# A change to a kernel

A Trainium2 kernel in raw Bass. Each change is traced through the code before it is run; then its result is given, and at the end why.

## The inputs

From the reference program:

~~~python
kernel_name = 'mk_seq_postln_d1_jaxref_r4_96e495'
~~~

The reference program's inputs, by name, type and shape:

~~~text
L0_attn_hidden_states: float32 [8, 512, 256]
L0_attn_w_qkv: float32 [1024, 256]
L0_attn_w_gated: float32 [512, 256]
L0_attn_w_proj: float32 [256, 512]
L0_attn_decay: float32 [8]
L0_ffn_gate_w: float32 [8, 256]
L0_ffn_fc1_w: float32 [8, 1024, 256]
L0_ffn_fc1_b: float32 [8, 1, 1024]
L0_ffn_fc2_w: float32 [8, 1024, 256]
L0_ffn_fc2_b: float32 [8, 1, 256]
~~~

## The kernel

This version passes the check below. Parts that the changes do not touch are left out, as marked.

~~~python
from contextlib import ExitStack
import numpy as np
import concourse.bass as bass
from concourse import mybir
from concourse.alu_op_type import AluOpType as ALU
F32 = mybir.dt.float32
F32R = mybir.dt.float32r
BF16 = mybir.dt.bfloat16
I32 = mybir.dt.int32
U32 = mybir.dt.uint32
ACT = mybir.ActivationFunctionType
AX = mybir.AxisListType.X
P = 128
B, T, D = 8, 512, 256
NH, DK, DV = 8, 32, 64
VD = NH * DV
NC = T // P
N = B * T
TILES = N // P
KD = D // P
E, H, TOPK = 8, 1024, 2
CAP = TOPK * N // E
SLOTS = E * CAP
HB = H // P
UT = 512
UM = UT // P
UNITS = SLOTS // UT
EPS = 1e-5
SKIP = 65536.0
LASTLAG = 3
def need(eng, sem, value):
    if not isinstance(value, int) or value > 0:
        eng.wait_ge(sem, value)
def hold(eng, sem, value, held):
    if not isinstance(value, int) or value > 0:
        eng.wait_ge(sem, value)
        eng.sem_inc(held, 1)
class Chunk:
    def __init__(self, b, c, lag=0):
        self.c = (c - lag) % NC
        self.b = b + (c - lag) // NC
        self.n = self.b * NC + self.c
        self.live = not isinstance(self.n, int) or 0 <= self.n < TILES
        self.par = self.c % 2
    def uses(self):
        return self.b * (NC // 2) + self.c // 2
def steps(eng, step):
    for b in range(2):
        for c in range(NC):
            step(b, c)
    with eng.Fori(2, B - 1) as b:
        for c in range(NC):
            step(b, c)
    for c in range(NC):
# ... lines 55 to 61 stand in the diff
        def sem(name):
            return top.enter_context(nc.semaphore(name))
        def sb(name, shape, dt=F32, ctx=top):
            return ctx.enter_context(nc.sbuf_tensor(name, shape, dt))
        decay_rows = dram("decay_rows", [NH, 512])
        x1_rows = dram("x1_rows", [N, D])
        acc_rows = dram("acc_rows", [N + CAP, D])
        slot_ids = dram("slot_ids", [TOPK * SLOTS, 2])
        count = sb("count", [P, TOPK * E])
        const = sb("const", [P, consts.shape[1]])
        landing = sb("landing", [P, KD * H + HB * D])
        w1_raw = landing[:, 0:KD * H].rearrange("p (k n) -> p k n", k=KD)
        w2_raw = landing[:, KD * H:].rearrange("p (k n) -> p k n", k=HB)
        expert_in = sem("expert_in")
        act_held, dve_held, pool_held = (sem(f"{x}_held") for x in ("act", "dve", "pool"))
        ident = const[:, 0:128]
        iota8 = const[:, 256:272].rearrange("p (j e) -> p j e", e=E)
        sign2 = const[:, 272:274]
        off2 = const[:, 274:276]
        token0 = const[:, 276:284].rearrange("p (c j) -> p c j", j=2)
        slot_no = const[:, 284:348].rearrange("p (e k) -> p e k", e=E)
# ... lines 83 to 89 stand in the diff
    ident, iota8, sign2, off2, token0 = (v[k] for k in ("ident", "iota8", "sign2", "off2", "token0"))
    before = const[:, 128:256]
    with ExitStack() as ctx:
        def sb(name, shape, dt=F32):
            return ctx.enter_context(nc.sbuf_tensor(name, shape, dt))
        def psum(name, shape):
            return ctx.enter_context(nc.psum_tensor(name, shape, F32))
        W3 = 2 * D + 2 * VD
        w_hi, w_lo = (sb(f"w_{x}", [P, KD, W3], F32R) for x in ("hi", "lo"))
        wp_hi, wp_lo = (sb(f"wp_{x}", [P, VD // P, D + E], F32R) for x in ("hi", "lo"))
        w_raw = raw[:, 0:KD * W3].rearrange("p (k n) -> p k n", k=KD)
        wp_raw = raw[:, KD * W3:KD * W3 + VD * 2].rearrange("p (k n) -> p k n", n=D)
        gw = sb("gw", [P, KD, E])
        gw_mid = sb("gw_mid", [P, KD, E])
        gx_hi, gx_lo = (sb(f"gx_{x}", [P, KD, E], F32R) for x in ("hi", "lo"))
        mean_of = sb("mean_of", [P, P])
        cos_t = sb("cos_t", [P, NC, 2 * D])
        sin_t = sb("sin_t", [P, NC, 2 * D])
        drow = sb("drow", [NH, 512])
        dpow = sb("dpow", [NH, 8])
        fade = sb("fade", [P, NH, P])
        fade_q = sb("fade_q", [P, 2, P])
        fade_k = fade[:, :, P - 1:P]
        fade_c = fade_q[:, :, P - 1]
        vmean = sb("vmean", [P, KD, NH])
        half_neg = sb("half_neg", [P, NH])
        before_b = sb("before_b", [P, P], BF16)
        ones_b = sb("ones_b", [P, P], BF16)
        token = sb("token", [P, NC, TOPK, 2])
        blank = sb("blank", [P, 2 * P])
        xt_raw = sb("xt_raw", [P, NC, KD, P])
        xt_hi, xt_lo = (sb(f"xt_{x}", [P, NC, KD, P], F32R) for x in ("hi", "lo"))
        x_tok = sb("x_tok", [P, NC, D])
        rot_a = sb("rot_a", [P, 2 * D])
        rot_b = sb("rot_b", [P, 2 * D])
        qk = sb("qk", [P, 2, 2 * D])
        k_fade = sb("k_fade", [P, 2, D])
        qk_t = sb("qk_t", [P, 2, 4, P])
        q_fade = sb("q_fade", [P, 2, 2, P])
        v_pad = sb("v_pad", [P, 2, NH, P])
        probs = sb("probs", [P, 2, NH, P])
        gate = sb("gate", [P, 2, VD])
        state = sb("state", [P, 2, 2, 4 * DV])
        state_c = sb("state_c", [P, 2, 2, DV])
        square = sb("square", [P, VD])
        ssum = sb("ssum", [P, 2, NH])
        svar = sb("svar", [P, NH])
        srstd = sb("srstd", [P, 2, NH])
        normed = sb("normed", [P, VD])
        gated = sb("gated", [P, 2, VD])
        gt_hi, gt_lo = (sb(f"gt_{x}", [P, VD // P, P], F32R) for x in ("hi", "lo"))
        z = sb("z", [P, 2, D])
        zstat = sb("zstat", [P, 2, 6])
        zmean = sb("zmean", [P, 2, 2])
        zvar = sb("zvar", [P, 1])
        zrstd = sb("zrstd", [P, 2, 1])
        zshift = sb("zshift", [P, 2, 1])
        x1 = sb("x1", [P, 2, D])
        best = sb("best", [P, 8])
        besti = sb("besti", [P, 8], U32)
        limit = sb("limit", [P, TOPK * E])
        hot = sb("hot", [P, 2, TOPK * E], BF16)
        place = sb("place", [P, TOPK * E])
        over = sb("over", [P, TOPK * E])
        slot_f = sb("slot_f", [P, 2])
        slot = sb("slot", [P, 2, 2], I32)
        ps_qk = psum("ps_qk", [P, 512])
        ps_t = psum("ps_t", [P, 512])
        ps_mix = psum("ps_mix", [P, 2048])
        ps_g, ps_v = ps_mix[:, 1024:1536], ps_mix[:, 1536:2048]
# ... lines 160 to 169 stand in the diff
        spread_set setup_step qk_sum kfade_done svar_done srstd_done zvar_done zrstd_done zshift_done state_c_done
        slot_done token_set spare_set""".split()
        s = {k: sem(k) for k in names}
        w_in, w_hi_done, w_lo_done = ([sem(f"{x}{j}") for j in range(4)] for x in ("w_in", "w_hi_done", "w_lo_done"))
        rope_in = [sem(f"rope_in{c}") for c in range(NC)]
        xt_in = [sem(f"xt_in{c}") for c in range(NC)]
        xk_in = [sem(f"xk_in{c}") for c in range(NC)]
        x1_saved = [sem(f"x1_saved{c}") for c in range(2)]
        ids_sent = [sem(f"ids_sent{c}") for c in range(NC)]
        col = [slice(512 * j, 512 * j + 512) for j in range(3)]
        parts = [(w_raw[:, :, c], w_hi[:, :, c], w_lo[:, :, c]) for c in col]
        parts.append((wp_raw, wp_hi[:, :, 0:D], wp_lo[:, :, 0:D]))
        wp_rows = probs[:, 1, :, :].rearrange("p h t -> p (h t)").rearrange("p (k n) -> p k n", k=KD)
        block = ctx.enter_context(nc.Block())
        @block.sync
        def _(sp):
            def load_columns(m):
                need(sp, s["xlo_done"], m.n - NC + 1)
                sp.dma_start(xt_raw[:, m.c], xT[:, :, bass.ds(m.n * P, P)]).then_inc(xt_in[m.c], 16)
            def load_rows(m):
                need(sp, s["z_done"], m.n - NC + 1)
                sp.dma_start(x_tok[:, m.c, :], xk[bass.ds(m.n * P, P), :]).then_inc(xk_in[m.c], 16)
            def load_rope(c):
                for t, row in ((cos_t, 0), (sin_t, 1)):
                    sp.dma_start(t[:, c, :], rope[row][:, c, :]).then_inc(rope_in[c], 16)
            sp.dma_start(dpow[:, 0:1], decay).then_inc(s["decay_in"], 16)
            load_columns(Chunk(0, 0))
            for j in (0, 1, 2):
                sp.dma_start(w_raw[:, :, col[j]], wT[:, :, col[j]]).then_inc(w_in[j], 16)
            sp.dma_start(const[:, :], consts).then_inc(s["const_in"], 16)
            sp.dma_start(gw[:, :, :], gwT).then_inc(s["gw_in"], 16)
            load_rope(0)
# ... lines 202 to 208 stand in the diff
            sp.dma_start(probs[:, 0], bass.AP(rows, 257, [[1, P], [512, NH], [1, P]])).then_inc(s["fades_in"], 16)
            for j in range(4):
                sp.dma_start(fade_q[DK * j:DK * j + DK, :, :],
                             bass.AP(rows, 512 * j + 128, [[0, DK], [2048, 2], [1, P]])).then_inc(s["fades_in"], 16)
            for c in range(2, NC):
                load_columns(Chunk(0, c))
            for c in range(1, NC):
                load_rope(c)
            for c in range(NC):
                load_rows(Chunk(0, c))
            sp.wait_ge(s["zero_set"], 2)
            for j in range(TOPK):
                half = slot_ids[j * SLOTS:(j + 1) * SLOTS, :].rearrange("(p c) o -> p (c o)", p=P)
                sp.dma_start(half, blank[:, 0:SLOTS * 2 // P]).then_inc(s["ids_set"], 16)
            for j in range(0, CAP, P):
                sp.dma_start(acc_rows[N + j:N + j + P, :], blank[:, :]).then_inc(s["spare_set"], 16)
            def step(b, c):
                m = Chunk(b + 1, c)
                if m.live and Chunk(b, c).live:
                    load_columns(m)
                m = Chunk(b, c, 2)
                if m.live:
                    sp.wait_ge(s["x1_done"], m.n + 1)
                    sp.dma_start(acc_rows[bass.ds(m.n * P, P), :], x1[:, m.par, :]).then_inc(x1_saved[m.par], 16)
                    sp.dma_start(x1_rows[bass.ds(m.n * P, P), :], x1[:, m.par, :]).then_inc(x1_saved[m.par], 16)
                    m = Chunk(m.b + 1, m.c)
                    if m.live:
                        load_rows(m)
# ... lines 237 to 242 stand in the diff
            for k in range(2):
                sp.wait_ge(x1_saved[k], 32 * TILES // 2)
            sp.wait_ge(v["expert_in"], 32)
            sp.wait_ge(s["spare_set"], 16 * CAP // P)
        @block.scalar
        def _(act):
            def split_x(m):
                act.wait_ge(xt_in[m.c], (m.b + 1) * 16)
                need(act, s["y_done"], m.n - NC + 1)
                act.activation(xt_hi[:, m.c], xt_raw[:, m.c], ACT.Copy).then_inc(s["xhi_done"], 1)
            def split_weights(j):
# ... lines 254 to 259 stand in the diff
            act.wait_ge(s["centred"], 1)
            split_weights(1)
            split_x(Chunk(0, 1))
            act.wait_ge(s["small_set"], 3)
            def step(b, c):
                m = Chunk(b, c, 3)
                if m.live:
                    act.wait_ge(s["zshift_done"], m.n + 1)
                    need(act, x1_saved[m.par], m.uses() * 32)
                    act.activation(x1[:, m.par, :], z[:, m.par, :], ACT.Identity, bias=zshift[:, m.par, :],
                                   scale=zrstd[:, m.par, :]).then_inc(s["x1_done"], 1)
                m = Chunk(b, c, 1)
                if m.live:
                    act.wait_ge(s["o_done"], m.n + 1)
                    need(act, s["ssum_done"], m.n)
                    act.activation(square[:, :], ps_o[:, :], ACT.Square, scale=DV ** -0.5).then_inc(s["square_done"], 1)
                m = Chunk(b, c)
                if m.live:
                    act.wait_ge(s["g_done"], m.n + 1)
                    need(act, s["gated_done"], m.n - 1)
                    act.activation(gate[:, m.par, :], ps_g, ACT.Silu).then_inc(s["gate_done"], 1)
                    act.wait_ge(s["v_done"], m.n + 1)
                    need(act, s["o_done"], m.n - 1)
                    vv = v_pad[:, m.par].rearrange("p (a two) (f c) -> p a (two f) c", two=2, c=DV)
                    act.activation(vv[:, :, ::3, :], ps_v.rearrange("p (a f c) -> p a f c", f=2, c=DV), ACT.Copy)\
                       .then_inc(s["v_out"], 1)
                    act.wait_ge(s["t_done"], m.n + 1)
                    need(act, s["s_done"], m.n - 1)
                    need(act, s["qfade_done"], m.b * (NC - 1) + max(m.c - 2, 0))
                    act.activation(qk_t[:, m.par].rearrange("p i t -> p (i t)"), ps_t[:, :], ACT.Copy)\
                       .then_inc(s["t_out"], 1)
                    if isinstance(m.n, int) and m.n == 0:
                        split_x(Chunk(0, 2))
                        split_x(Chunk(0, 3))
# ... lines 294 to 302 stand in the diff
                    need(act, s["y_done"], m.n)
                    act.activation(gt_hi[:, :, :].rearrange("p k t -> p (k t)"), ps_t[:, :], ACT.Copy)\
                       .then_inc(s["ghi_done"], 1)
                m = Chunk(b + 1, c, 2)
                if m.live and Chunk(b, c, 2).live:
                    split_x(m)
                m = Chunk(b, c)
                if m.live and m.c < NC - 1:
                    act.wait_ge(s["state_c_done"], m.b * (NC - 1) + m.c + 1)
                    need(act, s["o_done"], m.n)
                    for j in range(4):
# ... lines 314 to 319 stand in the diff
            def weights_ready(m, j):
                if isinstance(m.n, int) and m.n == 0:
                    pe.wait_ge(w_hi_done[j], 1)
                    pe.wait_ge(w_lo_done[j], 1)
            def three(out_, a_hi, a_lo, b_hi, b_lo, last, first=True):
                pe.matmul(out_, a_hi, b_hi, start=first, stop=False, skip_group_check=True)
                pe.matmul(out_, a_hi, b_lo, start=False, stop=False, skip_group_check=True)
                return pe.matmul(out_, a_lo, b_hi, start=False, stop=last, skip_group_check=True)
            def project(out_, m, col):
                for k in range(KD):
# ... lines 330 to 338 stand in the diff
                    weights_ready(m0, 0)
                    project(ps_qk[:, :], m0, 0).then_inc(s["qk_done"], 1)
                if m1.live:
                    need(pe, s["normed_done"], m1.n)
                    need(pe, s["state_c_done"], m1.b * (NC - 1) + min(m1.c + 1, NC - 1))
                    pe.wait_ge(s["probs_done"], m1.n + 1)
                    pe.wait_ge(s["v_out"], m1.n + 1)
                    for h in range(NH):
                        pair = h // 2
                        o = pe.matmul(ps_o[:, P * pair:P * pair + P], probs[:, m1.par, h, :], v_pad[:, m1.par, h, :],
                                      start=h == 0, stop=(m1.c == 0 and h == NH - 1), skip_group_check=True)
                    if m1.c > 0:
                        pe.wait_ge(s["qfade_done"], m1.b * (NC - 1) + m1.c)
                        pe.wait_ge(s["state_done"], m1.b * (NC - 1) + m1.c)
                        for g in range(2):
                            o = pe.matmul(ps_o[:, 256 * g:256 * g + 256], q_fade[:, m1.par, g, :], state[:, m1.par, g, :],
                                          start=False, stop=g == 1, skip_group_check=True)
                    o.then_inc(s["o_done"], 1)
                if m0.live:
                    need(pe, s["gate_done"], m0.n)
                    need(pe, s["probs_done"], m0.n)
                    weights_ready(m0, 2)
                    project(ps_g, m0, 2 * D + VD).then_inc(s["g_done"], 1)
                if m0.live:
                    need(pe, s["v_out"], m0.n)
                    weights_ready(m0, 1)
                    if isinstance(m0.n, int) and m0.n == 0:
                        for k in ("const_in", "gw_in"):
                            pe.wait_ge(s[k], 16)
                        pe.wait_ge(s["small_set"], 3)
                        pe.wait_ge(s["fixed"], 1)
                        for k in range(KD):
                            o = pe.matmul(ps_y[:, 480:480 + E], mean_of[:, :], gw[:, k, :], start=k == 0, stop=k == KD - 1)
                        o.then_inc(s["gm_done"], 1)
                    project(ps_v, m0, 2 * D).then_inc(s["v_done"], 1)
                    pe.wait_ge(s["qk_sum"], m0.n + 1)
                    need(pe, s["glo_done"], m0.n - 1)
                    need(pe, s["t_out"], m0.n)
                    for i in range(4):
                        o = pe.transpose(ps_t[:, P * i:P * i + P], qk[:, m0.par, P * i:P * i + P], ident)
                    o.then_inc(s["t_done"], 1)
                if m3.live:
                    pe.wait_ge(s["hot_done"], m3.n + 1)
                    if m0.live:
                        pe.wait_ge(s["rotated"], 2 * m0.n + 2)
                    else:
                        pe.wait_ge(s["count_done"], m3.n)
                    pe.matmul(ps_qk[:, 0:16], before_b[:, :], hot[:, m3.par, :], start=True, stop=True)
                    pe.matmul(ps_qk[:, 16:32], ones_b[:, :], hot[:, m3.par, :], start=True, stop=True).then_inc(s["c_done"], 1)
                if m2.live:
                    pe.wait_ge(s["glo_done"], m2.n + 1)
                    need(pe, s["z_done"], m2.n)
                    need(pe, s["besti_done"], m2.n)
                    weights_ready(m2, 3)
                    if isinstance(m2.n, int) and m2.n == 0:
                        pe.wait_ge(s["mixed_hi"], 2)
                        pe.wait_ge(s["mixed_lo"], 2)
                    for k in range(VD // P):
                        three(ps_y[:, 0:D + E], gt_hi[:, k, :], gt_lo[:, k, :], wp_hi[:, k, :], wp_lo[:, k, :],
                              False, k == 0)
                    for k in range(KD):
                        o = three(ps_y[:, D:D + E], xt_hi[:, m2.c, k, :], xt_lo[:, m2.c, k, :], gx_hi[:, k, :],
                                  gx_lo[:, k, :], k == KD - 1, False)
                    o.then_inc(s["y_done"], 1)
                if m0.live:
                    pe.wait_ge(s["t_out"], m0.n + 1)
                    pe.wait_ge(s["v_out"], m0.n + 1)
                    pe.wait_ge(s["gate_done"], m0.n + 1)
                    for g in range(2):
                        for j in range(4):
                            r = slice(DK * j, DK * j + DK)
                            o = pe.matmul(ps_s[:, j, P * g:P * g + P], qk_t[r, m0.par, 2 + g, :], qk_t[r, m0.par, g, :],
                                          start=True, stop=True)
                    o.then_inc(s["s_done"], 1)
                if m0.live and m0.c < NC - 1:
                    pe.wait_ge(s["kfade_done"], m0.b * (NC - 1) + m0.c + 1)
                    if m1.live:
                        pe.wait_ge(s["normed_done"], m1.n + 1)
                    for g in range(2):
                        for j in range(4):
                            h = 4 * g + j
                            o = pe.matmul(ps_o[DK * j:DK * j + DK, DV * g:DV * g + DV],
                                          k_fade[:, m0.par, DK * h:DK * h + DK],
# ... lines 422 to 429 stand in the diff
                                          start=k == 0, stop=k == KD - 1)
                    o.then_inc(s["gp_done"], 1)
                if m1.live:
                    pe.wait_ge(s["gated_done"], m1.n + 1)
                    if m0.live:
                        pe.wait_ge(s["t_out"], m0.n + 1)
                    for i in range(4):
                        o = pe.transpose(ps_t[:, P * i:P * i + P], gated[:, m1.par, P * i:P * i + P], ident)
                    o.then_inc(s["n_done"], 1)
            steps(pe, step)
        @block.vector
        def _(dve):
            def split_x(m):
                dve.wait_ge(s["xhi_done"], m.n + 1)
                dve.tensor_tensor(xt_lo[:, m.c], xt_raw[:, m.c], xt_hi[:, m.c].bitcast(F32), ALU.subtract)\
                   .then_inc(s["xlo_done"], 1)
            passed = [0]
            def chain(instruction):
                instruction.then_inc(s["setup_step"], 1)
                passed[0] += 1
                dve.wait_ge(s["setup_step"], passed[0])
            chain(dve.memset(drow[:, :], 0.0))
            chain(dve.memset(drow[:, 127:128], 1.0))
            dve.wait_ge(s["decay_in"], 16)
            for i in range(7):
                chain(dve.tensor_tensor(dpow[:, i + 1:i + 2], dpow[:, i:i + 1], dpow[:, i:i + 1], ALU.mult))
            for i in range(7):
                w = 1 << i
                chain(dve.tensor_scalar(drow[:, 127 + w:127 + 2 * w], drow[:, 127:127 + w], dpow[:, i:i + 1],
                                             None, ALU.mult))
            chain(dve.tensor_copy(drow[:, 255:256], dpow[:, 7:8]))
            dve.tensor_copy(drow[:, 256:512], drow[:, 0:256][:, ::-1]).then_inc(s["drow_ready"], 1)
            dve.memset(mean_of[:, :], 1.0 / D).then_inc(s["small_set"], 1)
            dve.memset(ones_b[:, :], 1.0)
            def split_weights(j):
                raw, high, low = parts[j]
                dve.wait_ge(w_hi_done[j], 1)
                dve.tensor_tensor(low, raw, high.bitcast(F32), ALU.subtract).then_inc(w_lo_done[j], 1)
            split_x(Chunk(0, 0))
            split_weights(0)
            dve.wait_ge(w_in[1], 16)
            wv = [w_raw[:, k, 2 * D:2 * D + VD].rearrange("p (h c) -> p h c", h=NH) for k in range(KD)]
            for k in range(KD):
                chain(dve.tensor_reduce(vmean[:, k, :], wv[k], AX, ALU.add))
            chain(dve.tensor_scalar(vmean[:, :, :], vmean[:, :, :], 1.0 / DV, None, ALU.mult))
            for k in range(KD):
                o = dve.tensor_tensor(wv[k], wv[k], vmean[:, k, :].unsqueeze(2).to_broadcast([P, NH, DV]), ALU.subtract)
            o.then_inc(s["centred"], 1)
            dve.wait_ge(s["const_in"], 16)
            dve.tensor_copy(before_b[:, :], before).then_inc(s["fixed"], 1)
            chain(dve.tensor_scalar(count[:, 0:E], iota8[:, 0, :], float(CAP), None, ALU.mult))
            chain(dve.tensor_scalar(count[:, E:2 * E], iota8[:, 1, :], -float(CAP), -float(SLOTS + CAP - 1), ALU.mult,
                                    ALU.add))
            chain(dve.tensor_scalar(limit[:, :], count[:, :], float(CAP), None, ALU.add))
            dve.wait_ge(s["centred"], 1)
            split_weights(1)
            dve.wait_ge(s["small_set"], 3)
            def step(b, c):
                m0, m1, m2, m3 = (Chunk(b, c, lag) for lag in range(4))
                if m2.live:
                    dve.wait_ge(s["ghi_done"], m2.n + 1)
                    dve.tensor_tensor(gt_lo[:, :, :].rearrange("p k t -> p (k t)"), ps_t[:, :],
                                      gt_hi[:, :, :].bitcast(F32).rearrange("p k t -> p (k t)"), ALU.subtract)\
                       .then_inc(s["glo_done"], 1)
                if m0.live:
                    dve.wait_ge(s["qk_done"], m0.n + 1)
                    need(dve, s["qk_sum"], m0.n)
                    if isinstance(b, int) and b == 0:
                        dve.wait_ge(rope_in[m0.c], 32)
                    dve.tensor_tensor(rot_a[:, :], ps_qk[:, :], cos_t[:, m0.c, :], ALU.mult).then_inc(s["rotated"], 1)
                    pairs = [t.rearrange("p (f two) -> p f two", two=2)
                             for t in (rot_b[:, :], ps_qk[:, :], sin_t[:, m0.c, :])]
                    dve.tensor_tensor(pairs[0], pairs[1][:, :, ::-1], pairs[2], ALU.mult).then_inc(s["rotated"], 1)
                if isinstance(m0.n, int) and m0.n == 0:
                    split_x(Chunk(0, 1))
                    dve.wait_ge(s["fades_in"], 16 * 5)
                    dve.tensor_copy(fade[:, :, :], probs[:, 0, :, ::-1]).then_inc(s["fade_set"], 1)
                    dve.wait_ge(s["fade_set"], 1)
                    dve.wait_ge(s["gm_done"], 1)
                    dve.tensor_tensor(gw_mid[:, :, :], gw[:, :, :], ps_y[:, 480:480 + E].unsqueeze(1).to_broadcast([P, KD, E]),
                                      ALU.subtract).then_inc(s["gw_centred"], 1)
                if isinstance(m0.n, int) and m0.n == 1:
# ... lines 512 to 517 stand in the diff
                    split_x(Chunk(0, 2))
                    split_x(Chunk(0, 3))
                if m1.live:
                    dve.wait_ge(s["square_done"], m1.n + 1)
                    need(dve, s["svar_done"], m1.n - 1)
                    dve.tensor_reduce(ssum[:, m1.par, :], square[:, :].rearrange("p (h c) -> p h c", h=NH), AX, ALU.add)\
                       .then_inc(s["ssum_done"], 1)
                if m1.live:
                    dve.wait_ge(s["srstd_done"], m1.n + 1)
                    need(dve, s["gated_done"], m1.n)
                    dve.tensor_tensor(normed[:, :].rearrange("p (h c) -> p h c", h=NH),
                                      ps_o[:, :].rearrange("p (h c) -> p h c", h=NH),
                                      srstd[:, m1.par, :].unsqueeze(2).to_broadcast([P, NH, DV]), ALU.mult)\
                       .then_inc(s["normed_done"], 1)
                    dve.wait_ge(s["normed_done"], m1.n + 1)
                    dve.wait_ge(s["gate_done"], m1.n + 1)
                    need(dve, s["n_done"], m1.n - 1)
                    dve.tensor_tensor(gated[:, m1.par, :], normed[:, :], gate[:, m1.par, :], ALU.mult)\
                       .then_inc(s["gated_done"], 1)
                if m3.live:
                    dve.wait_ge(s["c_done"], m3.n + 1)
                    need(dve, s["count_done"], m3.n)
                    dve.tensor_tensor(place[:, :], ps_qk[:, 0:16], count[:, :], ALU.add).then_inc(s["place_sum"], 1)
                    dve.wait_ge(s["place_sum"], m3.n + 1)
                    dve.tensor_tensor(count[:, :], ps_qk[:, 16:32], count[:, :], ALU.add).then_inc(s["count_done"], 1)
                if m2.live:
                    dve.wait_ge(s["y_done"], m2.n + 1)
                    dve.wait_ge(xk_in[m2.c], (m2.b + 1) * 16)
                    need(dve, s["x1_done"], m2.n - 1)
                    dve.tensor_tensor(z[:, m2.par, :], ps_y[:, 0:D], x_tok[:, m2.c, :], ALU.add)\
                       .then_inc(s["z_done"], 1)
                    dve.wait_ge(s["z_done"], m2.n + 1)
                    dve.bn_stats(zstat[:, m2.par, :], z[:, m2.par, :]).then_inc(s["zstat_done"], 1)
                    hold(dve, s["zstat_done"], m2.n + 1, v["dve_held"])
                    dve.bn_aggr(zmean[:, m2.par, :], zstat[:, m2.par, :]).then_inc(s["zmean_done"], 1)
                if m0.live:
                    dve.wait_ge(s["s_done"], m0.n + 1)
                    need(dve, s["o_done"], m0.n - 1)
                    by_row = [a.rearrange("p (g j) t -> p j g t", g=2) for a in (probs[:, m0.par], fade[:, :, :])]
                    dve.tensor_tensor(by_row[0], ps_s[:, :, 0:2 * P].rearrange("p j (g t) -> p j g t", g=2), by_row[1],
                                      ALU.mult).then_inc(s["probs_done"], 1)
                if m0.live and m0.c < NC - 1:
                    dve.wait_ge(s["u_done"], m0.b * (NC - 1) + m0.c + 1)
# ... lines 561 to 570 left out
                if m2.live:
                    dve.max(best[:, :], ps_y[:, D:D + E]).then_inc(s["best_done"], 1)
# ... lines 573 to 577 left out
                    dve.max_index(besti[:, :], best[:, :], ps_y[:, D:D + E]).then_inc(s["besti_done"], 1)
# ... lines 579 to 583 left out
                    need(dve, s["c_done"], m2.n - 1)
# ... lines 585 to 603 left out
        def _(pool):
# ... lines 605 to 608 left out
            pool.wait_ge(s["const_in"], 16)
# ... lines 610 to 616 left out
            def split_x(m):
                pool.wait_ge(s["xhi_done"], m.n + 1)
                pool.tensor_tensor(xt_lo[:, m.c], xt_raw[:, m.c], xt_hi[:, m.c].bitcast(F32), ALU.subtract)\
                    .then_inc(s["xlo_done"], 1)
            def rotated_sum(m):
                need(pool, s["t_done"], m.n - 1)
# ... lines 623 to 632 left out
            rotated_sum(Chunk(0, 0))
            def step(b, c):
                m0, m1, m2, m3 = (Chunk(b, c, lag) for lag in range(4))
# ... lines 636 to 642 left out
                if m0.live and m0.c < NC - 1:
                    if isinstance(m0.n, int) and m0.n == 0:
                        pool.wait_ge(s["fade_set"], 1)
                    need(pool, s["u_done"], m0.b * (NC - 1) + max(m0.c - 1, 0))
# ... lines 647 to 658 left out
                if m0.live and m0.c > 0:
                    pool.wait_ge(s["t_out"], m0.n + 1)
                    need(pool, s["o_done"], m0.n - 1)
                    pool.tensor_tensor(q_fade[:, m0.par], qk_t[:, m0.par, 0:2, :], fade_q[:, :, :], ALU.mult)\
                        .then_inc(s["qfade_done"], 1)
                if m3.live and Chunk(b + 1, c, 3).live:
                    split_x(Chunk(b + 1, c, 3))
                if isinstance(m0.n, int) and m0.n == 0:
                    split_weights(3)
                    pool.wait_ge(s["zero_set"], 3)
                    pool.wait_ge(s["ids_set"], 16 * TOPK)
                if Chunk(b, c, 4).live:
                    scatter_ids(Chunk(b, c, 4))
# ... lines 672 to 675 left out
                if Chunk(b, c, -1).live:
                    rotated_sum(Chunk(b, c, -1))
            steps(pool, step)
            scatter_ids(Chunk(B - 1, NC - 1))
            for k in range(NC):
                pool.wait_ge(ids_sent[k], 32 * B)
def phase_two(nc, sem, v):
    w1T, b1, w2, b2, out = (v[k] for k in ("w1T", "b1", "w2", "b2", "out"))
    x1_rows, slot_ids, acc_rows, count = (v[k] for k in ("x1_rows", "slot_ids", "acc_rows", "count"))
    w1_raw, w2_raw, expert_in = (v[k] for k in ("w1_raw", "w2_raw", "expert_in"))
    ident, slot_no, iota8 = (v[k] for k in ("ident", "slot_no", "iota8"))
# ... lines 687 to 694 left out
    with ExitStack() as ctx:
# ... lines 696 to 769 left out
        def _(sp):
            sp.dma_start(ids[:, :], slot_ids.rearrange("(c p) o -> c (p o)", p=P)).then_inc(s["ids_in"], 16)
            sp.dma_start(b1_all[:, :, :], b1).then_inc(s["bias_in"], 16)
            sp.dma_start(b2_all[:, :, :], bass.AP(b2.tensor, 0, [[0, P], [D, E], [1, D]])).then_inc(s["bias_in"], 16)
            with sp.Fori(1, E) as e:
                sp.wait_ge(s["wlo_done"], e * HB)
                sp.dma_start(w1_raw, w1T[bass.ds(e, 1)].rearrange("a p k n -> (a p) k n")).then_inc(expert_in, 16)
                sp.dma_start(w2_raw, w2[bass.ds(e, 1)].rearrange("a p k n -> (a p) k n")).then_inc(expert_in, 16)
# ... lines 778 to 789 left out
        def _(act):
            def weights(e, par, piece):
# ... lines 792 to 794 left out
                act.activation(w1_hi[:, par, :, c], w1_raw[:, :, c], ACT.Copy)
                act.activation(w2_hi[:, par, piece, :], w2_raw[:, piece, :], ACT.Copy).then_inc(s["whi_done"], 1)
            def turned(u, par):
                need(act, s["fc1_done"], (u - 1) * HB)
                for k in range(KD):
                    act.wait_ge(s["turned"], KD * u + k + 1)
                    act.activation(xg_hi[:, par, k, :], ps_x[:, UT * k:UT * k + UT], ACT.Copy).then_inc(s["xhi"], 1)
            def relu(e, u, k):
# ... lines 803 to 805 left out
                late = isinstance(u, int) and u >= EARLY
# ... lines 807 to 850 left out
        def _(pe):
# ... lines 852 to 855 left out
            def turn(u, par, nth):
                pe.wait_ge(gathered[par], 16 * UM * nth)
                need(pe, s["xlo"], KD * u)
                for k in range(KD):
                    for m in range(UM):
                        o = pe.transpose(ps_x[:, UT * k + P * m:UT * k + P * m + P], rows_in[:, par, m, P * k:P * k + P],
                                         ident)
# ... lines 863 to 889 left out
            for o in range(2):
                t = pe.transpose(ps_h[0][:, P * o:P * o + P], pairs_in[:, o, :], ident)
# ... lines 892 to 908 left out
        def _(dve):
# ... lines 910 to 920 left out
            def split(u, k):
                g = u * HB + k
                dve.wait_ge(s["relu_done"], g + 1)
                if not (isinstance(u, int) and u >= EARLY):
# ... lines 925 to 1134 left out
def _tables():
    f = np.float32
    pos = np.arange(T, dtype=f)
    freq = f(1) / (10000.0 ** (np.arange(D // 2) / (D // 2))).astype(f)
    phase = (pos[:, None] * freq[None, :]).astype(np.float64)
    width = ((np.arange(0, D, 2) + 0.4 * D) / (1.4 * D)).astype(f).astype(np.float64)
    grow = width[None, :] ** (pos[:, None].astype(np.float64) / 512.0)
    rope = np.zeros((2, T, 2, D), np.float64)
    for i, scale in enumerate((grow * DK ** -0.5, 1.0 / grow)):
        rope[0, :, i, :] = np.repeat(np.cos(phase) * scale, 2, axis=1)
        rope[1, :, i, 0::2] = -np.sin(phase) * scale
        rope[1, :, i, 1::2] = np.sin(phase) * scale
    rope = rope.reshape(2, NC, P, 2 * D).transpose(0, 2, 1, 3).astype(f)
    p = np.arange(P)
    token = [[[j * N + c * P - T for j in range(TOPK)] for c in range(NC)]]
    parts = [
        np.eye(P),
        (p[:, None] < p[None, :]),
        np.tile(np.arange(E), (P, TOPK)),
        np.tile([1, -1], (P, 1)),
        np.tile([0, SLOTS + CAP - 1], (P, 1)),
        (np.array(token) + p[:, None, None]).reshape(P, NC * TOPK),
        np.tile(np.arange(CAP // P) * P, (P, E)) + p[:, None],
    ]
    return np.ascontiguousarray(rope), np.concatenate(parts, axis=1).astype(f)
def kernel(**inputs):
    import numpy as _np
    import concourse.bacc as _bacc
    from concourse import mybir as _mybir
    from concourse.bass_utils import run_bass_kernel_spmd as _run
    x, w_qkv, w_gated, w_proj, decay, gate_w, w1, b1, w2, b2 = (
        _np.asarray(inputs[k]) for k in (
            "L0_attn_hidden_states", "L0_attn_w_qkv", "L0_attn_w_gated", "L0_attn_w_proj", "L0_attn_decay",
            "L0_ffn_gate_w", "L0_ffn_fc1_w", "L0_ffn_fc1_b", "L0_ffn_fc2_w", "L0_ffn_fc2_b"))
    rows = x.reshape(N, D)
    rope, consts = _tables()
    arrays = {
        "xT": rows.T.reshape(KD, P, N).transpose(1, 0, 2),
# ... lines 1173 to 1179 stand in the diff
        "b1": b1.reshape(E, HB, P).transpose(2, 0, 1),
        "w2": w2.reshape(E, HB, P, D).transpose(0, 2, 1, 3),
        "b2": b2.reshape(E, D),
        "rope": rope,
        "consts": consts,
    }
    arrays = {f"in_{k}": _np.ascontiguousarray(a) for k, a in arrays.items()}
    nc = _bacc.Bacc("TRN2", target_bir_lowering=False, num_devices=1)
    args = [nc.dram_tensor(k, a.shape, _mybir.dt.from_np(a.dtype), kind="ExternalInput").ap() for k, a in arrays.items()]
    args.append(nc.dram_tensor("out_0", (N, D), F32, kind="ExternalOutput").ap())
    moe_layer(nc, *args)
    r = _run(nc, [arrays], core_ids=[0])
    return r.results[0]["out_0"].reshape(B, T, D)
~~~

## The check

Each version is built for the chip and then run in the instruction-level simulator with its race detector on. The run must end, and the outputs must be finite and agree with the reference within bounds. A version can fail by a data race, a semaphore race, a deadlock, NaN or inf, wrong values, a read of memory that it has not written, or a refusal by the build. The simulator fills memory that was never written with NaN and refuses most reads of bytes that still belong to an earlier tile.

## Change 1, to the kernel above

~~~diff
--- before.py
+++ after.py
@@ -55,7 +55,7 @@
         step(B - 1, c)
     for c in range(LASTLAG):
         step(B, c)
-def moe_layer(nc, xT, xk, wT, wpT, wp, decay, gwT, w1T, b1, w2, b2, rope, consts, out):
+def moe_layer(nc, xT, xk, wT, wpT, decay, gwT, w1T, b1, w2, b2, rope, consts, out):
     with ExitStack() as top:
         def dram(name, shape, dt=F32):
             return nc.dram_tensor(name, shape, dt, kind="Internal").ap()
@@ -83,7 +83,7 @@
         phase_one(nc, sem, locals())
         phase_two(nc, sem, locals())
 def phase_one(nc, sem, v):
-    xT, xk, wT, wpT, wp, decay, gwT = (v[k] for k in ("xT", "xk", "wT", "wpT", "wp", "decay", "gwT"))
+    xT, xk, wT, wpT, decay, gwT = (v[k] for k in ("xT", "xk", "wT", "wpT", "decay", "gwT"))
     rope, consts = v["rope"], v["consts"]
     decay_rows, x1_rows, slot_ids, acc_rows = (v[k] for k in ("decay_rows", "x1_rows", "slot_ids", "acc_rows"))
     count, const, raw = (v[k] for k in ("count", "const", "landing"))
@@ -160,10 +160,10 @@
         ps_s = ps_mix[:, :].rearrange("p (j c) -> p j c", j=4)
         ps_o = psum("ps_o", [P, 512])
         ps_y = psum("ps_y", [P, 512])
-        names = """const_in decay_in wp_in drow_out fades_in fade_set gw_in ids_set
+        names = """const_in decay_in drow_out fades_in fade_set gw_in ids_set
         centred drow_ready fixed small_set zero_set
-        qk_done v_done g_done t_done s_done o_done u_done n_done y_done c_done gm_done gp_done
-        xhi_done v_out gate_done t_out square_done ghi_done mixed_hi
+        qk_done v_done g_done t_done s_done o_done u_done n_done y_done c_done gm_done gp_done wpt_done
+        xhi_done v_out gate_done t_out square_done ghi_done mixed_hi wpt_out
         xlo_done rotated qfade_done probs_done state_done ssum_done normed_done gated_done glo_done z_done
         zstat_done zmean_done x1_done best_done gw_centred mixed_lo besti_done hot_done place_sum over_set place_over place_mul
         place_done count_done
@@ -202,7 +202,6 @@
             sp.wait_ge(s["drow_ready"], 1)
             sp.dma_start(decay_rows, drow[:, :]).then_inc(s["drow_out"], 16)
             sp.dma_start(wp_raw, wpT).then_inc(w_in[3], 16)
-            sp.dma_start(wp_rows, wp).then_inc(s["wp_in"], 16)
             load_columns(Chunk(0, 1))
             sp.wait_ge(s["drow_out"], 16)
             rows = decay_rows.tensor
@@ -237,6 +236,7 @@
                 if isinstance(b, int) and b == 1 and c == 0:
                     for j in range(4):
                         sp.wait_ge(w_lo_done[j], 1)
+                    sp.wait_ge(s["gp_done"], 1)
                     sp.dma_start(v["w1_raw"], v["w1T"][0]).then_inc(v["expert_in"], 16)
                     sp.dma_start(v["w2_raw"], v["w2"][0]).then_inc(v["expert_in"], 16)
             steps(sp, step)
@@ -254,6 +254,9 @@
                 act.wait_ge(w_in[j], 16)
                 raw, high, _ = parts[j]
                 act.activation(high, raw, ACT.Copy).then_inc(w_hi_done[j], 1)
+            def proj_out(k):
+                act.wait_ge(s["wpt_done"], k + 1)
+                act.activation(wp_rows[:, k, :], ps_y[:, :], ACT.Copy).then_inc(s["wpt_out"], 1)
             split_x(Chunk(0, 0))
             split_weights(0)
             split_weights(2)
@@ -294,9 +297,9 @@
                         split_weights(3)
                         act.wait_ge(s["gw_centred"], 1)
                         act.activation(gx_hi[:, :, :], gw_mid[:, :, :], ACT.Copy).then_inc(s["mixed_hi"], 1)
-                        act.wait_ge(s["gp_done"], 1)
-                        act.activation(wp_hi[:, :, D:D + E], ps_y[:, 0:4 * E].rearrange("p (k e) -> p k e", e=E), ACT.Copy)\
-                           .then_inc(s["mixed_hi"], 1)
+                        proj_out(0)
+                    if isinstance(m.n, int) and m.n == 1:
+                        proj_out(1)
                 m = Chunk(b, c, 1)
                 if m.live:
                     act.wait_ge(s["n_done"], m.n + 1)
@@ -314,6 +317,10 @@
                         r = slice(DK * j, DK * j + DK)
                         o = act.activation(state[r, 1 - m.par, :, DV * j:DV * j + DV], state_c[r, 1 - m.par, :, :], ACT.Copy)
                     o.then_inc(s["state_done"], 1)
+                if isinstance(m.n, int) and m.n == 1:
+                    act.wait_ge(s["gp_done"], 1)
+                    act.activation(wp_hi[:, :, D:D + E], ps_y[:, 0:4 * E].rearrange("p (k e) -> p k e", e=E), ACT.Copy)\
+                       .then_inc(s["mixed_hi"], 1)
             steps(act, step)
         @block.tensor
         def _(pe):
@@ -330,9 +337,17 @@
                     o = three(out_, xt_hi[:, m.c, k, :], xt_lo[:, m.c, k, :], w_hi[:, k, col:col + 512],
                               w_lo[:, k, col:col + 512], k == KD - 1, k == 0)
                 return o
+            def turn_proj(k):
+                pe.wait_ge(w_in[3], 16)
+                for i in range(VD // P):
+                    o = pe.transpose(ps_y[:, P * i:P * i + P], wp_raw[:, i, P * k:P * k + P], ident)
+                o.then_inc(s["wpt_done"], 1)
             def step(b, c):
                 m0, m1, m2, m3 = (Chunk(b, c, lag) for lag in range(4))
                 if m0.live:
+                    if isinstance(m0.n, int) and m0.n == 1:
+                        pe.wait_ge(s["wpt_out"], 1)
+                        turn_proj(1)
                     pe.wait_ge(s["xlo_done"], m0.n + 1)
                     need(pe, s["rotated"], 2 * m0.n)
                     need(pe, s["count_done"], m0.n - 3)
@@ -422,8 +437,10 @@
                                           v_pad[:, m0.par, h, DV * (h % 2):DV * (h % 2) + DV], start=True, stop=True)
                     o.then_inc(s["u_done"], 1)
                 if isinstance(m0.n, int) and m0.n == 0:
-                    pe.wait_ge(s["wp_in"], 16)
                     pe.wait_ge(s["gw_centred"], 1)
+                    turn_proj(0)
+                if isinstance(m0.n, int) and m0.n == 1:
+                    pe.wait_ge(s["wpt_out"], 2)
                     for i in range(VD // P):
                         for k in range(KD):
                             o = pe.matmul(ps_y[:, E * i:E * i + E], wp_rows[:, k, P * i:P * i + P], gw_mid[:, k, :],
@@ -512,6 +529,7 @@
                     dve.wait_ge(s["mixed_hi"], 1)
                     dve.tensor_tensor(gx_lo[:, :, :], gw_mid[:, :, :], gx_hi[:, :, :].bitcast(F32), ALU.subtract)\
                        .then_inc(s["mixed_lo"], 1)
+                if isinstance(m0.n, int) and m0.n == 2:
                     dve.wait_ge(s["mixed_hi"], 2)
                     dve.tensor_tensor(wp_lo[:, :, D:D + E], ps_y[:, 0:4 * E].rearrange("p (k e) -> p k e", e=E),
                                       wp_hi[:, :, D:D + E].bitcast(F32), ALU.subtract).then_inc(s["mixed_lo"], 1)
@@ -1173,7 +1191,6 @@
         "xk": rows,
         "wT": _np.concatenate([w_qkv, w_gated], axis=0).T.reshape(KD, P, -1).transpose(1, 0, 2),
         "wpT": w_proj.T.reshape(VD // P, P, D).transpose(1, 0, 2),
-        "wp": w_proj.reshape(KD, P, VD).transpose(1, 0, 2),
         "decay": decay.reshape(NH, 1),
         "gwT": gate_w.T.reshape(KD, P, E).transpose(1, 0, 2),
         "w1T": w1.transpose(0, 2, 1).reshape(E, KD, P, H).transpose(0, 2, 1, 3),
~~~

### Trace

1. Hunks in order.
 - `moe_layer` and `phase_one` lose `wp`, and `arrays` loses `"wp"`, so the positional arguments stay matched.
 - Names: `wp_in` goes, `wpt_done` and `wpt_out` come.
 - SP: the load of `wp_rows` goes. A wait on `gp_done` is added before the w1 load into `landing`.
 - ACT: `proj_out(k)` copies `ps_y` [128,512] to `wp_rows[:, k, :]`, k=0 in chunk 0 and k=1 in chunk 1. The `wp_hi[:, :, D:]` copy moves to the end of step n==1.
 - PE: `turn_proj(k)` makes four transposes of `wp_raw` into `ps_y`, k=0 at the end of step 0 and k=1 at the start of step 1. The gate-product matmuls move from the end of step 0 to the end of step 1.
 - DVE: the `wp_lo[:, :, D:]` subtract moves from n==1 to n==2.

2. Are the new transposes legal and filled? `wp_raw[:, i, P*k:P*k+P]` is [128,128] fp32 in SBUF, and the output is 128 fp32 columns, so four fill 512 columns, one 2 KiB bank. `wp_raw` is loaded by `w_in[3]`, on which `turn_proj` waits. `ident` lies in `const`, and PE waited on `const_in` in step 0, before `gm_done`. The ScalarE copy from PSUM to fp32 SBUF is legal. Values: `wp_raw[p,i,d]` is w_proj[d, i*128+p]; transposed, row q and column i*128+p hold w_proj[k*128+q, i*128+p], which is what the removed `wp` array held. This agrees.

3. Is `ps_y` handed over cleanly? Step 0: `gm_done` gives columns 480:488, DVE reads them and posts `gw_centred`; PE waits on `gw_centred` before `turn_proj(0)`. ACT waits for `wpt_done` 1, copies, and posts `wpt_out` 1. PE at step 1 waits on `wpt_out` 1, then `turn_proj(1)`. ACT copies after `wpt_done` 2 and posts `wpt_out` 2; PE waits on 2 before the product. ACT and then DVE read columns 0:32, and PE's first `ps_y` write of chunk 0 in step 2 waits for `mixed_lo` 2. Every handover of the bank has its wait.

4. Can this cycle? ACT step 0 blocks on `wpt_done` 1, which PE posts at the end of step 0, needing `gw_centred`. DVE posts that after `fades_in` and `gm_done`, neither needing `proj_out(0)`. PE step 1 needs `wpt_out` 1, which ACT posts in step 0. ACT step 1 `proj_out(1)` needs `wpt_done` 2 from the start of PE step 1. The later `n_done` 1 wait in ACT comes after it, and PE posts `n_done` after the product. The final ACT wait on `gp_done` is met in step 1, and DVE's `mixed_hi` 2 in step 2 follows. No cycle appears in the printed lines.

5. Is `landing` safe against the w1 load? PE reads `wp_raw` in `turn_proj(1)`, before the product in PE order, and SP waits on `gp_done` 1. This is closed by the added line.

6. Who owns the bytes of `wp_rows`? The unchanged line is `wp_rows = probs[:, 1, :, :].rearrange(...)`. It is parity 1 of `probs`: 8 heads × 128 = 1024 floats = 2 × 512. `wp_rows[:,0]` is heads 0 to 3, `wp_rows[:,1]` heads 4 to 7. DVE's other writer is `dve.tensor_tensor(by_row[0], ...)` into `probs[:, m0.par]`. At n=0 it is `probs[:, 0]`, harmless. At n=1 it is `probs[:, 1]`, all eight heads.

7. What held that write back before the change? Formerly the product ran at the end of step 0, and DVE at n==1 waited `mixed_hi` 2, which followed `gp_done`, before its `probs[:, 1]` write. The second wait has moved to n==2, so at n==1 only `mixed_hi` 1 remains, which ACT posts for `gx_hi`, before `proj_out(0)`.

8. Which waits stand before DVE's write at n=1? They are `s_done` 2 and `need(o_done, 0)`, which is no wait. Earlier in the same DVE step come `qk_done` 2, `square_done` 1, `srstd_done` 1, `gate_done` 1 and so on, all for chunk 0 or the projection. PE posts `s_done` 2 after `t_out` 2, `v_out` 2 and `gate_done` 2; ACT issues those in step 1 before `proj_out(1)`. So `proj_out(0)` is ordered before the write, as ScalarE is a strict FIFO and PE itself waited on `wpt_out` 1.

9. Is `proj_out(1)` ordered with it? ACT runs it after posting `t_out` 2, with its only wait on `wpt_done` 2, posted at the start of PE step 1. DVE's write needs `s_done` 2 and nothing from `wpt_out` 2. Thus ACT's write of `probs[:, 1, 4:8]` and DVE's write of the same bytes are unordered: a write against a write.

10. Does the product fare better? PE reads `wp_rows[:, k, ...]` after `wpt_out` 2, at the end of step 1, after having posted `s_done` 2. DVE may be writing the same bytes, or have finished. PE's next wait on `probs_done` 2 is in step 2 as `m1.n + 1`. In step 1 PE waits on `u_done`'s predecessor `kfade_done` and on `normed_done` 1, and DVE issues the latter before the `probs` write. Nothing orders the read with the write. Even without overlap, heads 0 to 3 may already hold chunk 1 probabilities, so gate weights would be wrong. Likewise chunk 1's `ps_o` matmuls could read w_proj rows.

11. Could an omitted line close this? The omitted DVE lines around `u_done` lie after the DVE write; the DVE lines between `normed_done` and the write are printed, and no `gp_done` or `wpt_out` wait is among them.

12. Weighing: space, shapes, the `ps_y` bank and the semaphores hold. The aliasing of `wp_rows` with `probs[:, 1]` is broken by moving the product one chunk later. The unordered pair exists on every schedule and would be met in step 1, ahead of any output comparison. The wrong values are its consequence. The forecast is a data race on `probs[:, 1]` between DVE and ACT or PE.

Verdict before the run: it fails with a data race (chance of passing: 3 in 100).

### Result

The version failed with a data race.

~~~text
RaceCondition: Single-core race (core 0)
WRITE(probs) without proper synchronization with prior op READ(probs) which is PE instruction #95, but this WRITE is only synchronized with PE instructions through #86.
Prior Instruction I-925 :  PE Matmult wait:S[wpt_out]>=2 out=[dt.float32@ps_y_set:[[512, 128], [1, 8]]] in=[dt.float32@gw_mid_set:[[16, 128], [1, 8]], dt.float32@probs_set+1024:[[2048, 128], [1, 128]]] start_tensor_calc=True stop_tensor_calc=False tile_size=(128, 128) tile_position=(0, 0) 
Current Instruction I-2500 : DVE TensorTensor wait:S[s_done]>=2 out=[dt.float32@probs_set+1024:[[2048, 128], [128, 4], [512, 2], [1, 128]]] in=[dt.float32@ps_mix_set:[[2048, 128], [512, 4], [1, 256]], dt.float32@fade_set:[[1024, 128], [128, 4], [512, 2], [1, 128]]] op=AluOpType.mult  update:S[probs_done]++1
~~~

## Trying a fix

Step 10 found it: PE #95 (I-925) reads `wp_rows`, while DVE's I-2500 writes `probs+1024` after `s_done` 2, ordered only through PE #86. DVE needs `gp_done` first, which also covers ACT's copies. The moved `m0.n == 2` header also captured `split_x` for chunks 2 and 3: a deadlock.

~~~diff
--- before.py
+++ after.py
@@ -530,10 +530,10 @@
                     dve.tensor_tensor(gx_lo[:, :, :], gw_mid[:, :, :], gx_hi[:, :, :].bitcast(F32), ALU.subtract)\
                        .then_inc(s["mixed_lo"], 1)
+                    split_x(Chunk(0, 2))
+                    split_x(Chunk(0, 3))
                 if isinstance(m0.n, int) and m0.n == 2:
                     dve.wait_ge(s["mixed_hi"], 2)
                     dve.tensor_tensor(wp_lo[:, :, D:D + E], ps_y[:, 0:4 * E].rearrange("p (k e) -> p k e", e=E),
                                       wp_hi[:, :, D:D + E].bitcast(F32), ALU.subtract).then_inc(s["mixed_lo"], 1)
-                    split_x(Chunk(0, 2))
-                    split_x(Chunk(0, 3))
                 if m1.live:
                     dve.wait_ge(s["square_done"], m1.n + 1)
@@ -572,4 +572,6 @@
                     dve.wait_ge(s["s_done"], m0.n + 1)
                     need(dve, s["o_done"], m0.n - 1)
+                    if isinstance(m0.n, int) and m0.n == 1:
+                        dve.wait_ge(s["gp_done"], 1)
                     by_row = [a.rearrange("p (g j) t -> p j g t", g=2) for a in (probs[:, m0.par], fade[:, :, :])]
                     dve.tensor_tensor(by_row[0], ps_s[:, :, 0:2 * P].rearrange("p j (g t) -> p j g t", g=2), by_row[1],
~~~

`gp_done` follows the product, which follows `wpt_out` 2, so both users of the alias precede DVE's write. PE reaches it after `normed_done` 1, already issued, and `kfade_done` 2, whose Pool lines are left out and likely need no `probs_done` 2. Splitting chunks 2 and 3 in step 1 again posts `xlo_done` 3 before DVE waits on `qk_done` 3, which PE posts only after it. The remaining risk is a cycle through left-out lines; a pass is likely. Chance of passing: 90 in 100.

The patched version passed the check.

The run confirms that neither a race nor a deadlock is left in the simulator; the patched version was not run on a chip. No run tested the `split_x` hunk alone, so the deadlock it removes rests on the code. The patch cures the race, but DVE's chunk 1 score product can no longer overlap PE's `u_done` matmuls and gate product. Another mend is a separate buffer for `wp_rows`, space permitting. The reading of Pool's left-out lines was a guess.

## Why change 1 failed

The rule, from the message and the code: a write must be ordered after every earlier read or write of the same bytes. Before the change, DVE's wait for `mixed_hi` 2 at n==1 gave that order, since it followed `gp_done`.

The second rule, from the code: an engine must not wait for a count that depends on one it posts only later in its own order.

A chip would be harmed: the engines run independently, and DVE may overwrite w_proj rows before the product reads them, giving wrong gate weights; by the code the run would then hang in step 2 on the `split_x` deadlock and give no output (not run).

The trace in hindsight. Steps 7 to 10 decided it: the moved `mixed_hi` 2 wait, and `s_done` 2 posted before the product. The message confirms step 10's PE read. Step 9's ACT pair also follows from the code, but the message does not name it.

Step 4 is false: "No cycle appears in the printed lines". PE's chunk 2 projection waits for `xlo_done` 3, while DVE waited for `qk_done` 3 before the captured `split_x(Chunk(0, 2))`. That deadlock was not run, since the race was met first. The patched version returns both splits to n==1.

Step 12's "the semaphores hold" is false for the same reason. Step 1 leaves the moved splits out.

To carry over. When work on a buffer aliased with another is moved to a later step, check that the alias's next writer is ordered after the moved reads and writes, by a count posted after them or one that follows it. When a new `if` is inserted above existing lines, check which trailing statements it captures and who waits on them.
